# Layer-1 gate product moved from the vector engine to ScalarE and GpSimd, and the second statistics pass rolled into a loop

A Trainium2 kernel in raw Bass, reviewed for correctness before it was run.

## The reference

~~~python
import numpy as np
import jax
import jax.numpy as jnp
def _softmax(x, axis=-1):
    return jax.nn.softmax(x, axis=axis)
def _gelu(x):
    return jax.nn.gelu(x, approximate=True)
def _silu(x):
    return jax.nn.silu(x)
def _sigmoid(x):
    return jax.nn.sigmoid(x)
def _layernorm(x, axis=-1, eps=1e-05):
    m = jnp.mean(x, axis=axis, keepdims=True)
    v = jnp.var(x, axis=axis, keepdims=True)
    return (x - m) / jnp.sqrt(v + eps)
def _scatter_add(tgt, idx, src, axis=0):
    return tgt.at[idx].add(src)
def _segment_sum(src, seg, n):
    return jax.ops.segment_sum(src, seg, n)
kernel_name = 'mk_recurrent_d2_jaxref_r8_0e2e03'
def setup_inputs(seed: int=0):
    np.random.seed(seed)
    _w = jnp.asarray
    def _L0_attn_setup():
        import jax, jax.numpy as jnp
        import numpy as np
        B, N, D, H = (8, 512, 128, 16)
        HD = D // H
        EPS = 1e-05
        key = jax.random.key(seed)
        ks = jax.random.split(key, 18)
        s = 1.0 / np.sqrt(D)
        def lin(k):
            return (jax.random.normal(k, (D, D), jnp.float32) * s, jnp.zeros((D,), jnp.float32))
        Wg_w, Wg_b = lin(ks[0])
        Wr_w, Wr_b = lin(ks[1])
        Wk_w, Wk_b = lin(ks[2])
        Wv_w, Wv_b = lin(ks[3])
        Wo_w, Wo_b = lin(ks[4])
        mg = jax.random.uniform(ks[5], (D,), jnp.float32)
        mr = jax.random.uniform(ks[6], (D,), jnp.float32)
        mk = jax.random.uniform(ks[7], (D,), jnp.float32)
        mv = jax.random.uniform(ks[8], (D,), jnp.float32)
        w = jax.random.normal(ks[9], (H, HD), jnp.float32)
        u = jax.random.normal(ks[10], (H, HD), jnp.float32)
        x = jax.random.normal(ks[11], (B, N, D), jnp.float32)
        return {'x': x, 'Wg_w': Wg_w, 'Wg_b': Wg_b, 'Wr_w': Wr_w, 'Wr_b': Wr_b, 'Wk_w': Wk_w, 'Wk_b': Wk_b, 'Wv_w': Wv_w, 'Wv_b': Wv_b, 'Wo_w': Wo_w, 'Wo_b': Wo_b, 'mg': mg, 'mr': mr, 'mk': mk, 'mv': mv, 'w': w, 'u': u}
    _L0_attn_in = _L0_attn_setup()
    def _L0_ffn_setup():
        import jax, jax.numpy as jnp
        import numpy as np
        HIDDEN = 128
        NUM_EXPERTS = 8
        TOP_K = 2
        B, S = (2, 256)
        key = jax.random.key(seed)
        k1, k2, k3, k4, k5 = jax.random.split(key, 5)
        d, dff, E = (HIDDEN, 4 * HIDDEN, NUM_EXPERTS)
        x = jax.random.normal(k1, (B, S, d), dtype=jnp.float32)
        W1 = jax.random.normal(k2, (E, d, dff), dtype=jnp.float32) * (1.0 / np.sqrt(d))
        b1 = jax.random.normal(k3, (E, dff), dtype=jnp.float32) * 0.01
        W2 = jax.random.normal(k4, (E, dff, d), dtype=jnp.float32) * (1.0 / np.sqrt(dff))
        b2 = jax.random.normal(k5, (E, d), dtype=jnp.float32) * 0.01
        return {'x': x, 'W1': W1, 'b1': b1, 'W2': W2, 'b2': b2}
    _L0_ffn_in = _L0_ffn_setup()
    def _L1_attn_setup():
        import jax, jax.numpy as jnp
        import numpy as np
        N_HEADS = 16
        SCALE = 8.0
        key = jax.random.key(seed)
        k1, k2, k3, k4 = jax.random.split(key, 4)
        b, n, d_model, inner = (8, 256, 128, 128)
        x = jax.random.normal(k1, (b, n, d_model), dtype=jnp.float32)
        Wqkv = jax.random.normal(k2, (3 * inner, d_model), dtype=jnp.float32) * (1.0 / np.sqrt(d_model))
        Wproj = jax.random.normal(k3, (d_model, inner), dtype=jnp.float32) * (1.0 / np.sqrt(inner))
        bproj = jax.random.normal(k4, (d_model,), dtype=jnp.float32) * 0.01
        return {'x': x, 'Wqkv': Wqkv, 'Wproj': Wproj, 'bproj': bproj}
    _L1_attn_in = _L1_attn_setup()
    def _L1_ffn_setup():
        import jax, jax.numpy as jnp
        import numpy as np
        B, S, D, O, E, K = (2, 256, 128, 128, 8, 2)
        key = jax.random.key(seed)
        ks = jax.random.split(key, 6)
        def w(k, shape, fan_in):
            return jax.random.normal(k, shape, jnp.float32) * fan_in ** (-0.5)
        return {'x': jax.random.normal(ks[0], (B, S, D), jnp.float32), 'gate_w': w(ks[1], (E, D), D), 'gate_b': jnp.zeros((E,), jnp.float32), 'w1': w(ks[2], (E, D, O), D), 'b1': jnp.zeros((E, O), jnp.float32), 'w2': w(ks[3], (E, O, O), O), 'b2': jnp.zeros((E, O), jnp.float32), 'w3': w(ks[4], (E, O, O), O), 'b3': jnp.zeros((E, O), jnp.float32)}
    _L1_ffn_in = _L1_ffn_setup()
    _d = {'L0_attn_x': _L0_attn_in['x'], 'L0_attn_Wg_w': _L0_attn_in['Wg_w'], 'L0_attn_Wg_b': _L0_attn_in['Wg_b'], 'L0_attn_Wr_w': _L0_attn_in['Wr_w'], 'L0_attn_Wr_b': _L0_attn_in['Wr_b'], 'L0_attn_Wk_w': _L0_attn_in['Wk_w'], 'L0_attn_Wk_b': _L0_attn_in['Wk_b'], 'L0_attn_Wv_w': _L0_attn_in['Wv_w'], 'L0_attn_Wv_b': _L0_attn_in['Wv_b'], 'L0_attn_Wo_w': _L0_attn_in['Wo_w'], 'L0_attn_Wo_b': _L0_attn_in['Wo_b'], 'L0_attn_mg': _L0_attn_in['mg'], 'L0_attn_mr': _L0_attn_in['mr'], 'L0_attn_mk': _L0_attn_in['mk'], 'L0_attn_mv': _L0_attn_in['mv'], 'L0_attn_w': _L0_attn_in['w'], 'L0_attn_u': _L0_attn_in['u'], 'L0_ffn_W1': _L0_ffn_in['W1'], 'L0_ffn_b1': _L0_ffn_in['b1'], 'L0_ffn_W2': _L0_ffn_in['W2'], 'L0_ffn_b2': _L0_ffn_in['b2'], 'L1_attn_Wqkv': _L1_attn_in['Wqkv'], 'L1_attn_Wproj': _L1_attn_in['Wproj'], 'L1_attn_bproj': _L1_attn_in['bproj'], 'L1_ffn_gate_w': _L1_ffn_in['gate_w'], 'L1_ffn_gate_b': _L1_ffn_in['gate_b'], 'L1_ffn_w1': _L1_ffn_in['w1'], 'L1_ffn_b1': _L1_ffn_in['b1'], 'L1_ffn_w2': _L1_ffn_in['w2'], 'L1_ffn_b2': _L1_ffn_in['b2'], 'L1_ffn_w3': _L1_ffn_in['w3'], 'L1_ffn_b3': _L1_ffn_in['b3']}
    _x0 = _d['L0_attn_x']
    _d['L0_attn_x'] = jax.random.normal(jax.random.fold_in(jax.random.key(seed), 1), (32, 256, 128), dtype=_x0.dtype)
    del _x0
    return _d
def reference(L0_attn_x, L0_attn_Wg_w, L0_attn_Wg_b, L0_attn_Wr_w, L0_attn_Wr_b, L0_attn_Wk_w, L0_attn_Wk_b, L0_attn_Wv_w, L0_attn_Wv_b, L0_attn_Wo_w, L0_attn_Wo_b, L0_attn_mg, L0_attn_mr, L0_attn_mk, L0_attn_mv, L0_attn_w, L0_attn_u, L0_ffn_W1, L0_ffn_b1, L0_ffn_W2, L0_ffn_b2, L1_attn_Wqkv, L1_attn_Wproj, L1_attn_bproj, L1_ffn_gate_w, L1_ffn_gate_b, L1_ffn_w1, L1_ffn_b1, L1_ffn_w2, L1_ffn_b2, L1_ffn_w3, L1_ffn_b3):
    def _L0_attn_ref(x, Wg_w, Wg_b, Wr_w, Wr_b, Wk_w, Wk_b, Wv_w, Wv_b, Wo_w, Wo_b, mg, mr, mk, mv, w, u):
        import jax, jax.numpy as jnp
        import numpy as np
        B, N, D, H = (8, 512, 128, 16)
        HD = D // H
        EPS = 1e-05
        b, n, d = x.shape
        x_shift = jnp.roll(x, shift=1, axis=1)
        def mix(m, W, bias):
            return (m * x + (1.0 - m) * x_shift) @ W.T + bias
        g = mix(mg, Wg_w, Wg_b).reshape(b, n, H, HD)
        r = mix(mr, Wr_w, Wr_b).reshape(b, n, H, HD)
        k = mix(mk, Wk_w, Wk_b).reshape(b, n, H, HD)
        v = mix(mv, Wv_w, Wv_b).reshape(b, n, H, HD)
        kv = k * v
        decay = jnp.exp(-jnp.exp(w))
        kv_t = jnp.swapaxes(kv, 0, 1)
        def step(acc, kvt):
            acc = decay * acc + kvt
            return (acc, acc)
        _, accs = jax.lax.scan(step, jnp.zeros((b, H, HD), x.dtype), kv_t)
        wkv = jnp.swapaxes(accs, 0, 1) + u * kv
        rw = r * wkv
        mean = jnp.mean(rw, axis=-1, keepdims=True)
        var = jnp.var(rw, axis=-1, keepdims=True)
        ln = (rw - mean) * jax.lax.rsqrt(var + EPS)
        out = (jax.nn.sigmoid(g) * ln).reshape(b, n, d)
        return out @ Wo_w.T + Wo_b
    def _L0_ffn_ref(x, W1, b1, W2, b2):
        import jax, jax.numpy as jnp
        import numpy as np
        HIDDEN = 128
        NUM_EXPERTS = 8
        TOP_K = 2
        B, S = (2, 256)
        Bm, Sm, d = x.shape
        E = W1.shape[0]
        x_flat = x.reshape(-1, d)
        h = jnp.mod(x_flat[:, :TOP_K].sum(axis=1).astype(jnp.int32), E)
        sel = jnp.stack([h, jnp.mod(h + 1, E)], axis=1)
        def step(acc, params):
            e, W1e, b1e, W2e, b2e = params
            w = jnp.any(sel == e, axis=1).astype(x.dtype) / TOP_K
            y = jnp.maximum(x_flat @ W1e + b1e, 0.0) @ W2e + b2e
            return (acc + w[:, None] * y, None)
        init = jnp.zeros_like(x_flat)
        out_flat, _ = jax.lax.scan(step, init, (jnp.arange(E), W1, b1, W2, b2))
        return out_flat.reshape(Bm, Sm, d)
    def _L1_attn_ref(x, Wqkv, Wproj, bproj):
        import jax, jax.numpy as jnp
        import numpy as np
        N_HEADS = 16
        SCALE = 8.0
        b, n, _ = x.shape
        qkv = jnp.einsum('bnm,fm->bnf', x, Wqkv)
        qkv = qkv.reshape(b, n, N_HEADS, -1)
        dh = qkv.shape[3] // 3
        q, k, v = (qkv[..., :dh], qkv[..., dh:2 * dh], qkv[..., 2 * dh:])
        scores = jnp.einsum('bnhd,bngd->bnhg', q, k) / SCALE
        attn = jax.nn.softmax(scores, axis=-1)
        out = jnp.einsum('bnhg,bngd->bnhd', attn, v)
        out = out.reshape(b, n, -1)
        return jnp.einsum('bni,mi->bnm', out, Wproj) + bproj
    def _L1_ffn_ref(x, gate_w, gate_b, w1, b1, w2, b2, w3, b3):
        import jax, jax.numpy as jnp
        import numpy as np
        B, S, D, O, E, K = (2, 256, 128, 128, 8, 2)
        probs = jax.nn.softmax(x @ gate_w.T + gate_b, axis=-1)
        _, topi = jax.lax.top_k(probs, K)
        onehot = jax.nn.one_hot(topi, E, dtype=probs.dtype)
        cw = jnp.einsum('bske,bsk->bse', onehot, probs[..., :K])
        out = jnp.zeros(x.shape[:2] + (O,), x.dtype)
        for e in range(E):
            h = jax.nn.relu(x @ w1[e] + b1[e])
            h = jax.nn.relu(h @ w2[e] + b2[e])
            h = h @ w3[e] + b3[e]
            out = out + cw[..., e:e + 1] * h
        return out
    x = L0_attn_x
    xn = _layernorm(x, axis=-1)
    s = _L0_attn_ref(xn, L0_attn_Wg_w, L0_attn_Wg_b, L0_attn_Wr_w, L0_attn_Wr_b, L0_attn_Wk_w, L0_attn_Wk_b, L0_attn_Wv_w, L0_attn_Wv_b, L0_attn_Wo_w, L0_attn_Wo_b, L0_attn_mg, L0_attn_mr, L0_attn_mk, L0_attn_mv, L0_attn_w, L0_attn_u)
    g = _silu(_L0_ffn_ref(xn, L0_ffn_W1, L0_ffn_b1, L0_ffn_W2, L0_ffn_b2))
    x = x + s * g
    xn = _layernorm(x, axis=-1)
    s = _L1_attn_ref(xn, L1_attn_Wqkv, L1_attn_Wproj, L1_attn_bproj)
    g = _silu(_L1_ffn_ref(xn, L1_ffn_gate_w, L1_ffn_gate_b, L1_ffn_w1, L1_ffn_b1, L1_ffn_w2, L1_ffn_b2, L1_ffn_w3, L1_ffn_b3))
    x = x + s * g
    return x
_drawn_inputs = setup_inputs
def setup_inputs(seed=0):
    import zlib
    import numpy as np
    out = dict(_drawn_inputs(seed))
    spreads = {'L0_attn_Wg_b': (0.0, 0.8),
     'L0_attn_Wr_b': (0.0, 0.292),
     'L0_attn_Wk_b': (0.0, 0.1),
     'L0_attn_Wv_b': (0.0, 0.299),
     'L0_attn_Wo_b': (0.0, 0.297),
     'L1_ffn_gate_b': (0.0, 0.8),
     'L1_ffn_b1': (0.0, 0.8),
     'L1_ffn_b2': (0.0, 0.8),
     'L1_ffn_b3': (0.0, 2.0)}
    factors = {'L0_ffn_b1': 8.0,
     'L0_ffn_b2': 8.0,
     'L1_attn_Wqkv': 3.469,
     'L1_attn_Wproj': 3.424,
     'L1_attn_bproj': 48.038,
     'L1_ffn_gate_w': 3.655,
     'L1_ffn_w1': 5.086,
     'L1_ffn_w2': 4.396,
     'L1_ffn_w3': 3.525}
    for name, (base, spread) in spreads.items():
        noise = np.random.default_rng([zlib.crc32(name.encode()), seed]).standard_normal(out[name].shape)
        drawn = base * np.exp(spread * noise) if base else spread * noise
        out[name] = jnp.asarray(drawn.astype(out[name].dtype))
    for name, factor in factors.items():
        out[name] = (out[name] * factor).astype(out[name].dtype)
    return out
~~~

## The kernel before

This version passed the check below.

Parts that the change does not touch are left out, as marked.

~~~python
import concourse.bass as bass
from concourse import mybir
from contextlib import ExitStack
P = 128
TB = 4
NT = TB * P
SEQ = 256
NSEQ = NT // SEQ
H, HD = 16, 8
E = 8
FF = 512
FC = FF // P
EPS = 1e-5
C_MIX = 0
C_BR, C_BK, C_BV, C_U, C_W = 4, 5, 6, 7, 8
C_LB1 = 9
C_LB2 = C_LB1 + E
C_BG = C_LB2 + E
NCOL = C_BG + 1
PE_AV = (2,)
G_, R_, K_, V_ = 0, 1, 2, 3
MIXED = (R_, G_)
RW = P + 1
NU = 6
# ... lines 25 to 46 left out
def two_layers(nc, x, w4, wo, w1b, w2, wqkv, wproj, gate, l1, l2, l3, cols, rows, b2, b3, consts, out):
    fp = mybir.dt.float32
    i32 = mybir.dt.int32
    ALU = mybir.AluOpType
    ACT = mybir.ActivationFunctionType
    X = mybir.AxisListType.X
    ntok = x.shape[0]
    NTILE = ntok // P
    NB = ntok // NT
    NTL = -(-(NTILE + E - 1) // NU) * NU
    NONE = 1 << 24
    WB = FF + FC
    xs = nc.dram_tensor("xs", [NTL * P, RW], fp).ap()
    gs = nc.dram_tensor("gs", [ntok, P], fp).ap()
    ctx = ExitStack()
    with ctx:
        def sb(name, shape, dt=fp):
            return ctx.enter_context(nc.sbuf_tensor(name, shape, dt))
        def bank(name):
            return ctx.enter_context(nc.psum_tensor(name, [P, 512], fp))
        def sem(name):
            return ctx.enter_context(nc.semaphore(name))
        def signal(name, per=1, start=0):
            return Signal(sem(name), per, start)
        x_all = sb("x_all", [P, NTILE, P])
        s_all = sb("s_all", [P, NTILE, P])
        st_all = sb("st_all", [P, NTILE, 6])
        mv_all = sb("mv_all", [P, NTILE, 2])
        rstd_all = sb("rstd_all", [P, NTILE])
# ... lines 76 to 105 left out
        ew = sb("ew", [P, 2])
        ones = sb("ones", [P, SEQ])
        eps1 = sb("eps1", [P, 2])
        WORK = 16384
# ... lines 110 to 156 left out
        S = [part(H * H) for _ in range(2)]
        A = [part(H * H) for _ in range(2)]
        mx = [part(H) for _ in range(2)]
        den, rden = part(TB * H), part(TB * H)
        red = part(P)
        o1, oT1, th1, gy = (part(NT) for _ in range(4))
        y = [part(NT) for _ in range(2)]
        ysc = [part(NT) for _ in range(2)]
# ... lines 165 to 220 left out
        b_xq = signal("b_xq")
        b_lg = signal("b_lg")
        b_lgs = signal("b_lgs")
        b_ex = signal("b_ex")
        b_cw = signal("b_cw")
        b_cwTp = signal("b_cwTp")
        b_cwT = signal("b_cwT")
        b_y0 = signal("b_y0")
        b_yi = signal("b_yi")
        b_qkvp = signal("b_qkvp", TB)
        b_kv = signal("b_kv", TB)
        b_qk = signal("b_qk", TB)
        b_sc = signal("b_sc", TB)
        b_a = signal("b_a", TB)
        b_av = signal("b_av", TB)
        b_avp = signal("b_avp", max(1, len(PE_AV)))
        b_avr = signal("b_avr", max(1, TB - len(PE_AV)))
        b_of = signal("b_of", TB)
        b_oTp = signal("b_oTp")
        b_oT = signal("b_oT")
        b_s = signal("b_s")
        b_h = signal("b_h", 2 * E)
        b_hs = signal("b_hs", 2 * E, 2)
        b_y = signal("b_y", E)
        b_ys = signal("b_ys", E, 1)
        b_ya = signal("b_ya", E, 2)
        b_th = signal("b_th")
        b_gy = signal("b_gy")
        b_sp = signal("b_sp")
        b_sb = signal("b_sb")
        b_fin = signal("b_fin", 1, 1)
        b_out = signal("b_out")
        def hid(n, e, edge=False):
            if n == 1:
                return 1 if edge else 2 * e
            return 2 * e + 3 - edge
        def tiles(i):
            return bass.ds(i * TB, TB)
        def tile_of(i, j):
            return bass.ds(i * TB + j, 1)
        def col(n):
            return cols_sb[:, n:n + 1]
        def byt(ap):
            return ap.rearrange("p (j d) -> p j d", j=TB)
        def byseq(ap):
            return ap.rearrange("p (b t) -> p b t", b=NSEQ)
        def av_summed(t):
            pe = [u for u in range(TB) if u in PE_AV]
            no = [u for u in range(TB) if u not in PE_AV]
            return (b_avp, pe.index(t) + 1) if t in pe else (b_avr, no.index(t) + 1)
        block = ctx.enter_context(nc.Block())
        NX = 4
        CH = NTILE // NX
# ... lines 274 to 276 left out
        NI = NTL // NU
        W_ALL, WB_ALL, WE_ALL = 16 * 8, 16 * 7, 16 * 3
        @block.sync
        def _(sp):
            for c in range(NX):
                sp.dma_start(x_all[:, c * CH:(c + 1) * CH, :], x_v[:, c * CH:(c + 1) * CH, :]).then_inc(x_in[c], 16)
            sp.dma_start(rows_sb[:, :], rows.partition_broadcast(P)).then_inc(w_in, 16)
            sp.dma_start(cols_sb[:, :], cols).then_inc(w_in, 16)
# ... lines 285 to 304 left out
            for u in range(NU):
                sp.dma_start(xsb[u], xs_v[u]).then_inc(e_ld[u], 16)
            with sp.Fori(1, NI) as i:
                for u in range(NU):
                    sp.wait_ge(e_sc[u], i * 16)
                    sp.dma_start(xsb[u], xs_v[bass.ds(i * NU + u, 1)].rearrange("k p r -> (k p) r")).then_inc(e_ld[u], 16)
            for u in range(NU):
                sp.wait_ge(e_sc[u], NI * 16)
            for c in range(NX):
                sp.dma_start(g_all[:, c * CH:(c + 1) * CH, :], g_v[:, c * CH:(c + 1) * CH, :]).then_inc(g_in[c], 16)
            out_v = out.rearrange("(n j p) d -> n p j d", j=TB, p=P)
            with sp.Fori(0, NB) as i:
                sp.wait_ge(b_out.sem, b_out.at(i, 1))
                sp.dma_start(out_v[bass.ds(i, 1)].rearrange("n p j d -> (n p) j d"), obuf[:, :, :]).then_inc(out_done, 16)
            sp.wait_ge(out_done, 16 * (NB + 1))
        @block.gpsimd
        def _(pool):
            pool.sem_inc(b_ya.sem, 2)
            pool.sem_inc(b_fin.sem, 1)
            pool.sem_inc(out_done, 16)
            nc.gpsimd.memset(fill, 0.0)
            nc.gpsimd.iota(tid[:, :], pattern=[[P, NTILE]], base=0, channel_multiplier=1).then_inc(tid_ready, 1)
            nc.gpsimd.drain()
            nc.gpsimd.memset(fill[:, :, P:RW].bitcast(i32), NONE).then_inc(fill_ready, 1)
            pool.wait_ge(fill_done, 16 * (NTL // 9))
            def scatter(n, p):
                pool.wait_ge(a_xn.sem, a_xn.at(n, 1))
                pool.sem_inc(pool_turn, 1)
                for j in range(TB):
                    nc.gpsimd.indirect_dma_start(xs, bass.IndirectOffsetOnAxis(idx[p][:, j:j + 1], 0), xnrow[p][:, j, :], None).then_inc(a_scat[p], 16)
            def add_bias(n):
                pool.wait_ge(a_se.sem, a_se.at(n, 1))
                nc.gpsimd.tensor_tensor(s_all[:, tiles(n), :], s_all[:, tiles(n), :], bo_bc.unsqueeze(1).to_broadcast([P, TB, P]), ALU.add).then_inc(a_bo.sem, 1)
            def differences(n, p, first=False):
                pool.wait_ge(a_xnT.sem, a_xnT.at(n, 1))
                if not first:
                    pool.wait_ge(a_mix.sem, a_mix.at(n, 0))
                nc.gpsimd.tensor_tensor(byseq(diff), xnT[p][:, :, 1:SEQ + 1], xnT[p][:, :, 0:SEQ], ALU.subtract).then_inc(a_d.sem, 1)
            differences(0, 0, first=True)
            scatter(0, 0)
# ... lines 345 to 348 left out
            scatter(3, 1)
            with pool.Fori(0, (NB - 4) // 2) as r:
                for p in (1, 0):
                    i = r * 2 + (2 - p)
# ... lines 353 to 356 left out
            for n in range(NB - 4, NB):
                add_bias(n)
            with pool.Fori(0, NI) as i:
                for u in range(NU):
                    pool.wait_ge(e_g.sem, e_g.at(i * NU + u, 1))
                    pool.sem_inc(pool_turn, 1)
                    nc.gpsimd.indirect_dma_start(gs, bass.IndirectOffsetOnAxis(xsb[u][:, P:RW].bitcast(i32), 0), gout[u], None,
                                                 bounds_check=ntok - 1, oob_is_err=False).then_inc(e_sc[u], 16)
            for c in range(NX):
                pool.wait_ge(sg_ready, c + 1)
                c_ = slice(c * CH, (c + 1) * CH)
                nc.gpsimd.tensor_tensor(x_all[:, c_, :], x_all[:, c_, :], s_all[:, c_, :], ALU.add).then_inc(x1_ready, 1)
            def weigh_v(i, t, first):
                pool.wait_ge(b_a.sem, b_a.at(i, t + 1))
                s_, n = av_summed((t + 2) % TB)
                if t >= 2:
                    pool.wait_ge(s_.sem, s_.at(i, n))
                elif not first:
                    pool.wait_ge(s_.sem, s_.at(i, n - s_.per))
                a_b = A[t % 2].rearrange("p (h g) -> p g h", h=H).unsqueeze(3).to_broadcast([P, H, H, HD])
                v_b = kvs[:, t, :, HD:2 * HD].unsqueeze(2).to_broadcast([P, H, H, HD])
                nc.gpsimd.tensor_tensor(av[t % 2].rearrange("p (g h d) -> p g h d", g=H, h=H), a_b, v_b, ALU.mult).then_inc(b_av.sem, 1)
            def add_expert(i, p, e):
                if e == 0:
                    pool.wait_ge(b_yi.sem, b_yi.at(i, 1))
                else:
                    pool.wait_ge(b_ya.sem, b_ya.at(i, e))
                pool.wait_ge(b_ys.sem, b_ys.at(i, e + 1))
                nc.gpsimd.tensor_tensor(y[p], y[p], ysc[e % 2], ALU.add).then_inc(b_ya.sem, 1)
            def add_x(i):
                pool.wait_ge(b_sp.sem, b_sp.at(i, 1))
                nc.gpsimd.tensor_tensor(byt(sp1), byt(sp1), hbp.unsqueeze(1).to_broadcast([P, TB, P]), ALU.add).then_inc(b_sb.sem, 1)
                pool.wait_ge(b_sb.sem, b_sb.at(i, 1))
                pool.wait_ge(b_gy.sem, b_gy.at(i, 1))
                nc.gpsimd.tensor_tensor(fin, sp1, gy, ALU.mult).then_inc(b_fin.sem, 1)
                pool.wait_ge(b_fin.sem, b_fin.at(i, 1))
                pool.wait_ge(out_done, i * 16 + 16)
                nc.gpsimd.tensor_tensor(obuf[:, :, :], byt(fin), x_all[:, tiles(i), :], ALU.add).then_inc(b_out.sem, 1)
            def layer1(i, p, first=False):
                if not first:
                    add_expert(i - 1, 1 - p, 7)
                weigh_v(i, 0, first)
                add_expert(i, p, 0)
                for t in range(1, TB):
                    add_expert(i, p, 2 * t - 1)
                    weigh_v(i, t, first)
                    add_expert(i, p, 2 * t)
                if not first:
                    add_x(i - 1)
            layer1(0, 0, first=True)
            with pool.Fori(0, (NB - 2) // 2) as r:
                layer1(r * 2 + 1, 1)
                layer1(r * 2 + 2, 0)
            layer1(NB - 1, 1)
            add_expert(NB - 1, 1, 7)
            add_x(NB - 1)
        @block.scalar
        def _(act):
            av_ = nc.scalar.activation
            act.wait_ge(w_in, W_ALL)
            av_(ew[:, 0:1], col(C_W), ACT.Exp).then_inc(act_own, 1)
            act.wait_ge(act_own, 1)
            av_(ew[:, 1:2], ew[:, 0:1], ACT.Exp, scale=-1.0).then_inc(w_decay, 1)
            act.sem_inc(a_se.sem, 1)
            act.sem_inc(b_hs.sem, 2)
            act.sem_inc(b_ys.sem, 1)
            act.wait_ge(var_ready, 1)
            av_(rstd_all[:, :], mv_all[:, :, 1], ACT.Sqrt, bias=eps1[:, 0:1]).then_inc(sd_ready, 1)
            def copy_xnT(n, p):
                act.wait_ge(a_xT.sem, a_xT.at(n, 1))
                tp = banks[0][:, :].rearrange("p (b t) -> p b t", b=NSEQ)
                av_(xnT[p][:, :, 1:SEQ + 1], tp, ACT.Copy)
                av_(xnT[p][:, :, 0:1], tp[:, :, SEQ - 1:SEQ], ACT.Copy).then_inc(a_xnT.sem, 1)
            def values0(n):
                act.wait_ge(a_proj.sem, a_proj.at(n, 1))
                av_(v1, banks[1][:, :], ACT.Identity, bias=col(C_BV)).then_inc(a_v.sem, 1)
            def gate0(n, p):
                act.wait_ge(a_proj.sem, a_proj.at(n, 4))
                av_(th[p], banks[4][:, :], ACT.Tanh, bias=hbg[:, :], scale=0.5).then_inc(a_th.sem, 1)
            def out0(n):
                act.wait_ge(a_s.sem, a_s.at(n, 1))
                av_(s_all[:, tiles(n), :], byt(banks[6][:, :]), ACT.Copy).then_inc(a_se.sem, 1)
            def block0(i, p, first=False, left=3):
                if left >= 2:
                    copy_xnT(i + 2, p)
                act.wait_ge(a_c.sem, a_c.at(i, 1))
                av_(sq, banks[5][:, :], ACT.Square).then_inc(a_sq.sem, 1)
                act.wait_ge(a_vs.sem, a_vs.at(i, 1))
                av_(sd, vs, ACT.Sqrt, bias=eps1[:, 1:2], scale=4.0 / HD).then_inc(a_sd.sem, 1)
                if left >= 1:
                    values0(i + 1)
# ... lines 448 to 456 left out
            block0(0, 0, first=True)
            with act.Fori(0, (NB - 4) // 2) as r:
                for p in (1, 0):
                    block0(r * 2 + (2 - p), p)
# ... lines 461 to 463 left out
            def rows_T(k, b):
                act.wait_ge(e_T.sem, e_T.at(k, 1))
                av_(xsT[b], banks[0][:, b * P:(b + 1) * P], ACT.Copy).then_inc(e_xs.sem, 1)
            def tile0(k, u, first=False, last=False):
                b = u % 2
                act.wait_ge(e_h.sem, e_h.at(k, 1))
                for c in range(FC):
                    r = av_(hs[b][:, c, :], banks[2 + 2 * b][:, c * P:(c + 1) * P], ACT.Relu, bias=wc[b][:, 0, FF + c:FF + c + 1])
                r.then_inc(e_r0.sem, 1)
                if not last:
                    rows_T(k + 2, b)
                if not first:
                    act.wait_ge(e_yv.sem, e_yv.at(k - 1, 1))
                    av_(the[1 - b], ye[1 - b], ACT.Tanh, scale=0.5).then_inc(e_th.sem, 1)
            rows_T(0, 0)
            rows_T(1, 1)
            for u in range(NU):
                tile0(u, u, first=(u == 0))
            with act.Fori(1, NI - 1) as i:
                for u in range(NU):
                    tile0(i * NU + u, u)
            for u in range(NU):
                tile0(NTL - NU + u, u, last=(u >= NU - 2))
            act.wait_ge(e_yv.sem, e_yv.at(NTL - 1, 1))
            av_(the[1], ye[1], ACT.Tanh, scale=0.5).then_inc(e_th.sem, 1)
            act.wait_ge(var2_ready, 1)
            av_(rstd_all[:, :], mv_all[:, :, 1], ACT.Sqrt, bias=eps1[:, 0:1]).then_inc(sd2_ready, 1)
            def normalise1(i, first=False):
                if not first:
                    act.wait_ge(b_xT.sem, b_xT.at(i, 0))
                for j in range(TB):
                    t = tile_of(i, j)
                    r = av_(xn1[:, j, :], x_all[:, t, :], ACT.Identity, scale=rstd_all[:, t], bias=nmr_all[:, t])
                r.then_inc(b_xn.sem, 1)
            def copy_sp(i):
                act.wait_ge(b_s.sem, b_s.at(i, 1))
                act.wait_ge(b_fin.sem, b_fin.at(i, 0))
                av_(sp1, banks[3][:, :], ACT.Copy, scale=0.5).then_inc(b_sp.sem, 1)
            def relu_hidden(i, n, e, edge=False):
                k = hid(n, e, edge)
                act.wait_ge(b_h.sem, b_h.at(i, k))
                av_((h1s, h2s)[n - 1][e % 2][:, :], banks[4 + k % 2][:, :], ACT.Relu,
                    bias=col((C_LB1, C_LB2)[n - 1] + e)).then_inc(b_hs.sem, 1)
            def weigh_expert(i, p, e):
                act.wait_ge(b_y.sem, b_y.at(i, e + 1))
                act.wait_ge(b_ya.sem, b_ya.at(i, e - 1))
                for j in range(TB):
                    r = av_(ysc[e % 2][:, j * P:(j + 1) * P], banks[6][:, j * P:(j + 1) * P], ACT.Copy, scale=cw_[p][:, j, e:e + 1])
                r.then_inc(b_ys.sem, 1)
            def hidden_step(i, e, last=False):
                if e < E - 1:
                    relu_hidden(i, 1, e + 1)
                elif not last:
                    relu_hidden(i + 1, 1, 0)
                relu_hidden(i, 2, e, last)
            def expert_step(i, p, e, first=False, last=False):
                hidden_step(i, e, last)
                if e:
                    weigh_expert(i, p, e - 1)
                elif not first:
                    weigh_expert(i - 1, 1 - p, E - 1)
            def exps(i, t):
                act.wait_ge(b_sc.sem, b_sc.at(i, t + 1))
                av_(A[t % 2], S[t % 2], ACT.Exp, scale=0.125).then_inc(b_a.sem, 1)
            def copy_kv(i, t, first):
                act.wait_ge(b_qkvp.sem, b_qkvp.at(i, t + 1))
                if not first:
                    act.wait_ge(b_av.sem, b_av.at(i, t + 1 - TB))
                av_(kvs[:, t], banks[1 + t % 2][:, 0:3 * P].rearrange("p (h c) -> p h c", h=H)[:, :, HD:3 * HD], ACT.Copy).then_inc(b_kv.sem, 1)
            def copy_xT(i, p):
                act.wait_ge(b_xT.sem, b_xT.at(i, 1))
                av_(xT[p], banks[0][:, :], ACT.Copy).then_inc(b_xq.sem, 1)
            def copy_oT(i):
                act.wait_ge(b_oTp.sem, b_oTp.at(i, 1))
                av_(oT1, banks[0][:, :], ACT.Copy).then_inc(b_oT.sem, 1)
            def tanh1(i, p):
                act.wait_ge(b_ya.sem, b_ya.at(i, E))
                av_(th1, y[p], ACT.Tanh, scale=0.5).then_inc(b_th.sem, 1)
            def start_y(i, p):
                act.wait_ge(b_y0.sem, b_y0.at(i, 1))
                av_(y[p], banks[3][:, :], ACT.Copy).then_inc(b_yi.sem, 1)
            def copy_wT(i):
                act.wait_ge(b_cwTp.sem, b_cwTp.at(i, 1))
                av_(wT[:, :], banks[3][0:E, :], ACT.Copy).then_inc(b_cwT.sem, 1)
            def exp_gate(i):
                act.wait_ge(b_lgs.sem, b_lgs.at(i, 1))
                av_(gw[1], gw[0], ACT.Exp).then_inc(b_ex.sem, 1)
            def layer1(i, p, first=False, last=False):
                copy_kv(i, 1, first)
                expert_step(i, p, 0, first)
                hidden_step(i, 1)
                copy_wT(i)
                weigh_expert(i, p, 0)
                exps(i, 0)
                start_y(i, p)
                copy_kv(i, 2, first)
                expert_step(i, p, 2)
                if not first:
                    tanh1(i - 1, 1 - p)
                    copy_oT(i - 1)
                if not last:
                    normalise1(i + 1)
                exps(i, 1)
                expert_step(i, p, 3)
# ... lines 568 to 587 left out
            layer1(0, 0, first=True)
            with act.Fori(0, (NB - 2) // 2) as r:
                layer1(r * 2 + 1, 1)
                layer1(r * 2 + 2, 0)
# ... lines 592 to 597 left out
        def _(dve):
# ... lines 599 to 603 left out
            v.memset(eps1[:, 1:2], 4 * EPS)
            link(v.memset(ones[:, :], 1.0))
            def stats(c):
                with dve.Fori(c * CH // 8, (c + 1) * CH // 8) as i:
                    for j in range(8):
                        t = bass.ds(i * 8 + j, 1)
                        v.bn_stats(st_all[:, t, :], x_all[:, t, :])
            def mean_var():
                me, qe, mo, qo = (st_all[:, :, n] for n in (1, 2, 4, 5))
                mean, var = mv_all[:, :, 0], mv_all[:, :, 1]
                link(v.tensor_tensor(mean, me, mo, ALU.subtract))
# ... lines 615 to 619 left out
                link(v.tensor_scalar(mean, mean, 0.5, None, ALU.mult))
            for c in range(NX):
                dve.wait_ge(x_in[c], 16)
                stats(c)
            dve.drain()
            mean_var()
# ... lines 626 to 628 left out
            def weights0():
                dve.wait_ge(w_in, W_ALL)
                dve.wait_ge(w_decay, 1)
                v.tensor_scalar(decay[:, :], ones[:, :], ew[:, 1:2], None, ALU.mult)
                v.tensor_scalar(hbg[:, :], col(C_BG), 0.5, None, ALU.mult)
                link(v.tensor_scalar(omm[:, :], cols_sb[:, C_MIX:C_MIX + 4], -1.0, 1.0, ALU.mult, ALU.add))
# ... lines 635 to 643 left out
            def routing():
                wide = [P, NTILE, 2]
                link(v.tensor_tensor(x01, x_all[:, :, 0:2], mv_all[:, :, 0:1].to_broadcast(wide), ALU.subtract))
                link(v.tensor_tensor(x01, x01, rstd_all[:, :].unsqueeze(2).to_broadcast(wide), ALU.mult))
                c_sum, c_abs, c_fl, c_gt, c_sg, c_0 = cls[0:6]
# ... lines 649 to 665 left out
                for c in range(E):
                    last = v.tensor_tensor_scan(cum[:, c, :], ones[:, 0:NTILE], total[:, :, c], 0.0, ALU.mult, ALU.add)
                link(last)
                n_, nt, end, base = ncl
                link(v.tensor_scalar(ncli, cum[:, :, NTILE - 1], float(P - 1), None, ALU.add))
                link(v.tensor_scalar(ncli, ncli, P.bit_length() - 1, None, ALU.logical_shift_right))
                link(v.tensor_copy(nt, ncli))
                link(v.tensor_tensor_scan(end, ones[:, 0:E], nt, 0.0, ALU.mult, ALU.add))
                link(v.tensor_tensor(base, end, nt, ALU.subtract))
                link(v.tensor_scalar(base, base, float(P), None, ALU.mult))
# ... lines 676 to 687 left out
            def rows0(n, p, before):
# ... lines 689 to 693 left out
                for j in range(TB):
                    t = tile_of(n, j)
                    last = v.tensor_scalar(xnrow[p][:, j, 0:P], x_all[:, t, :], mv_all[:, t, 0], rstd_all[:, t], ALU.subtract, ALU.mult)
                last.then_inc(a_xn.sem, 1)
            def kv0(n):
# ... lines 699 to 740 left out
            block0(0, 0, 1, first=True)
            with dve.Fori(0, (NB - 4) // 2) as r:
                own.enter(r, 2 * 5)
                for p in (1, 0):
# ... lines 745 to 748 left out
            def class_weights(k, b):
                c = dve.value_load(tcls[0:1, bass.ds(k, 1)], min_val=0, max_val=E - 1)
                v.tensor_copy(wc[b], w1x[:, bass.ds(c, 2), :]).then_inc(e_wc.sem, 1)
            def outputs0(k, b):
                c = dve.value_load(tcls[0:1, bass.ds(k, 1)], min_val=0, max_val=E - 1)
                dve.wait_ge(e_y.sem, e_y.at(k, 1))
                v.scalar_tensor_tensor(ye[b].unsqueeze(1), banks[6 + b][:, 0:P].unsqueeze(1), 0.5, b2p[:, bass.ds(c, 1), :], ALU.mult, ALU.add).then_inc(e_yv.sem, 1)
            def silu0(k, u):
                b = u % 2
# ... lines 758 to 768 left out
                    dve.wait_ge(e_r0.sem, e_r0.at(k, 1))
                    dve.wait_ge(e_r1.sem, e_r1.at(k, 1))
                    class_weights(k + 2, b)
                if not first:
                    silu0(k - 1, (u - 1) % NU)
            last_biases0()
            dve.wait_ge(we_in, WE_ALL)
            dve.wait_ge(a_se.sem, a_se.at(NB, 0))
            for p in range(2):
                dve.wait_ge(a_scat[p], NB // 2 * 16 * TB)
            class_weights(0, 0)
            class_weights(1, 1)
            for u in range(NU):
                tile0(u, u, first=(u == 0))
            with dve.Fori(1, NI - 1) as i:
                for u in range(NU):
                    tile0(i * NU + u, u)
            for u in range(NU):
                tile0(NTL - NU + u, u, copy=(u < NU - 2))
            outputs0(NTL - 1, 1)
            silu0(NTL - 1, NU - 1)
            dve.wait_ge(a_bo.sem, a_bo.at(NB, 0))
            for c in range(NX):
                c_ = slice(c * CH, (c + 1) * CH)
                dve.wait_ge(g_in[c], 16)
                v.scalar_tensor_tensor(s_all[:, c_, :], s_all[:, c_, :], 0.5, g_all[:, c_, :], ALU.mult, ALU.mult).then_inc(sg_ready, 1)
            for c in range(NX):
                dve.wait_ge(x1_ready, c + 1)
                stats(c)
            dve.drain()
            mean_var()
            dve.sem_inc(var2_ready, 1)
            dve.wait_ge(sd2_ready, 1)
            link(v.reciprocal(rstd_all[:, :], rstd_all[:, :]))
            v.tensor_scalar(hbp[:, :], bp_bc, 0.5, None, ALU.mult)
            v.scalar_tensor_tensor(nmr_all[:, :], mv_all[:, :, 0], -1.0, rstd_all[:, :], ALU.mult, ALU.mult).then_inc(norm_ready, 1)
            own_at = {}
            def product(i, t):
                dve.wait_ge(b_kv.sem, b_kv.at(i, t + 1))
                q_b = banks[1 + t % 2][:, 0:3 * P].rearrange("p (h c) -> p h c", h=H)[:, :, 0:HD].unsqueeze(2).to_broadcast([P, H, H, HD])
                k_b = kvs[:, t, :, 0:HD].unsqueeze(1).to_broadcast([P, H, H, HD])
                v.tensor_tensor(prod.rearrange("p (h g d) -> p h g d", h=H, g=H), q_b, k_b, ALU.mult).then_inc(b_qk.sem, 1)
            def scores(i, t):
                dve.wait_ge(b_qk.sem, b_qk.at(i, t + 1))
                own_at["scores"] = own.add(v.tensor_reduce(S[t % 2], prod.rearrange("p (s d) -> p s d", d=HD), X, ALU.add))
            def maxima(i, t):
                dve.wait_ge(dve_own, own_at["scores"])
                own_at["maxima"] = own.add(v.tensor_reduce(mx[t % 2], S[t % 2].rearrange("p (h g) -> p h g", h=H), X, ALU.max))
            def less_maxima(i, t):
                dve.wait_ge(dve_own, own_at["maxima"])
                s3 = S[t % 2].rearrange("p (h g) -> p h g", h=H)
                v.tensor_tensor(s3, s3, mx[t % 2].unsqueeze(2).to_broadcast([P, H, H]), ALU.subtract).then_inc(b_sc.sem, 1)
            def denominators(i, t):
                dve.wait_ge(b_a.sem, b_a.at(i, t + 1))
                own_at["den"] = own.add(v.tensor_reduce(den[:, t * H:(t + 1) * H], A[t % 2].rearrange("p (h g) -> p h g", h=H), X, ALU.add))
# ... lines 824 to 872 left out
                own_at["s4"] = own.add(v.tensor_tensor(eq, eq, rv, ALU.mult))
            def second_5():
                dve.wait_ge(dve_own, own_at["s4"])
                own_at["s5"] = own.add(v.tensor_reduce(r_, eq, X, ALU.max))
            def second_6():
                dve.wait_ge(dve_own, own_at["s5"])
                own_at["s6"] = own.add(v.tensor_tensor(second, rv, b_(r_), ALU.is_equal))
            def exp_sum():
                own_at["z"] = own.add(v.tensor_reduce(z_, ex, X, ALU.add))
            def inverse_exp_sum():
                dve.wait_ge(dve_own, own_at["z"])
                own_at["z2"] = own.add(v.reciprocal(z2, z_))
            def probabilities():
                dve.wait_ge(dve_own, own_at["z2"])
                own_at["p01"] = own.add(v.tensor_tensor(p01, ex[:, :, 0:2], z2.unsqueeze(2).to_broadcast([P, TB, 2]), ALU.mult))
            def first_weight():
                dve.wait_ge(dve_own, own_at["p01"])
                v.tensor_tensor(first_, first_, b_(p01[:, :, 0]), ALU.mult)
            def second_weight():
                dve.wait_ge(dve_own, own_at["s6"])
                own_at["w"] = own.add(v.tensor_tensor(second, second, b_(p01[:, :, 1]), ALU.mult))
            def expert_weights(i, p, first=False):
                if not first:
                    dve.wait_ge(b_ys.sem, b_ys.at(i, -E))
                dve.wait_ge(dve_own, own_at["w"])
                v.tensor_tensor(cw_[p], first_, second, ALU.add).then_inc(b_cw.sem, 1)
            def gated(i, p):
                dve.wait_ge(b_th.sem, b_th.at(i, 1))
                dve.wait_ge(b_fin.sem, b_fin.at(i, 0))
                v.scalar_tensor_tensor(gy, th1, 1.0, y[p], ALU.add, ALU.mult).then_inc(b_gy.sem, 1)
            def route(i, p, first=False):
                first_1(i)
                first_2()
                first_3()
                second_1(i)
                exp_sum()
                second_2()
                inverse_exp_sum()
                second_3()
                probabilities()
                second_4()
                first_weight()
                second_5()
                second_6()
                second_weight()
                expert_weights(i, p, first)
            def layer1(i, p, first=False, last=False):
                if not first:
                    sum_av(i - 1, 2)
                    heads_out(i - 1, 2)
                product(i, 0)
                if not first:
                    denominators(i - 1, 3)
                scores(i, 0)
                if not first:
                    inverses(i - 1, 3)
                maxima(i, 0)
                less_maxima(i, 0)
                if not first:
                    sum_av(i - 1, 3)
                    heads_out(i - 1, 3)
                product(i, 1)
                denominators(i, 0)
                scores(i, 1)
                inverses(i, 0)
                maxima(i, 1)
                less_maxima(i, 1)
                if not first:
                    dve.wait_ge(b_oTp.sem, b_oTp.at(i - 1, 1))
                sum_av(i, 0)
                heads_out(i, 0)
                product(i, 2)
                denominators(i, 1)
                scores(i, 2)
                inverses(i, 1)
                maxima(i, 2)
                if not first:
                    gated(i - 1, 1 - p)
                less_maxima(i, 2)
                sum_av(i, 1)
                if not last:
                    logits(i + 1)
                heads_out(i, 1)
                if not last:
                    max_logit()
                product(i, 3)
                if not last:
                    less_max_logit()
                denominators(i, 2)
                scores(i, 3)
                if not last:
                    first_1(i + 1)
                maxima(i, 3)
                if not last:
                    first_2()
                less_maxima(i, 3)
                if not last:
                    first_3()
                inverses(i, 2)
                if not last:
                    second_1(i + 1)
                    exp_sum()
                    second_2()
                    inverse_exp_sum()
                    second_3()
                    probabilities()
                    second_4()
                    first_weight()
                    second_5()
                    second_6()
                    second_weight()
                    expert_weights(i + 1, 1 - p, first)
            logits(0)
            max_logit()
            less_max_logit()
            route(0, 0, True)
            layer1(0, 0, first=True)
            with dve.Fori(0, (NB - 2) // 2) as r:
                own.enter(r, 2 * (4 * TB + 15))
                layer1(r * 2 + 1, 1)
                layer1(r * 2 + 2, 0)
            own.leave((NB - 2) // 2)
            layer1(NB - 1, 1, last=True)
            sum_av(NB - 1, 2)
            denominators(NB - 1, 3)
            dve.wait_ge(dve_own, own_at["rden"])
            heads_out(NB - 1, 2)
            inverses(NB - 1, 3)
            sum_av(NB - 1, 3)
            dve.wait_ge(dve_own, own_at["rden"])
            heads_out(NB - 1, 3)
            gated(NB - 1, 1)
        @block.tensor
        def _(pe):
            mm = nc.tensor.matmul
            def tr(src, done, dst=0):
                for j in range(TB):
                    last = nc.tensor.transpose(banks[dst][:, j * P:(j + 1) * P], src[:, j, :], ident[:, :])
                last.then_inc(done.sem, 1)
            def token_major(dst, src, rhs, done):
                for j in range(TB):
                    last = mm(dst[:, j * P:(j + 1) * P], src[:, j * P:(j + 1) * P], rhs, start=True, stop=True)
                last.then_inc(done.sem, 1)
            pe.wait_ge(w_in, W_ALL)
            pe.wait_ge(onehot_ready, 1)
            mm(banks[1][:, :], below[:, :], onehot, start=True, stop=True)
            mm(banks[2][:, :], ones[:, 0:P], onehot, start=True, stop=True).then_inc(counts_done, 1)
            def rows_T0(n, p):
                pe.wait_ge(a_xn.sem, a_xn.at(n, 1))
                tr(xnrow[p][:, :, 0:P], a_xT)
            def project0(n, p, first=False):
                pe.wait_ge(a_xnT.sem, a_xnT.at(n, 1))
                for m, b in ((V_, 1), (K_, 2), (R_, 3), (G_, 4)):
                    dst = banks[b][:, :].rearrange("p (b t) -> p b t", b=NSEQ)
                    if m == G_ and not first:
                        pe.wait_ge(a_th.sem, a_th.at(n, 0))
                    if m in MIXED:
                        pe.wait_ge(a_mix.sem, a_mix.at(n, 1))
# ... lines 1031 to 1056 left out
            block0(0, 0, first=True)
            with pe.Fori(0, (NB - 4) // 2) as r:
                for p in (1, 0):
                    block0(r * 2 + (2 - p), p)
# ... lines 1061 to 1075 left out
            def out0(k, u):
                b = u % 2
                cl = pe.value_load(tcls[0:1, bass.ds(k, 1)], min_val=0, max_val=E - 1)
                pe.wait_ge(e_yv.sem, e_yv.at(k, -1))
                for e in range(2):
                    pe.wait_ge((e_r0, e_r1)[e].sem, (e_r0, e_r1)[e].at(k, 1))
                    for c in range(FC):
                        n = e * FC + c
                        last = mm(banks[6 + b][:, 0:P], hs[b][:, n, :], w2x[:, bass.ds(cl + e, 1), c, :],
                                  start=(n == 0), stop=(n == 2 * FC - 1))
                last.then_inc(e_y.sem, 1)
# ... lines 1087 to 1097 left out
            for u in range(NU):
                tile0(u, u, 1)
            with pe.Fori(1, NI - 1) as i:
                for u in range(NU):
                    tile0(i * NU + u, u, i + 1)
# ... lines 1103 to 1196 left out
            layer1(0, 0, first=True)
            with pe.Fori(0, (NB - 2) // 2) as r:
                layer1(r * 2 + 1, 1)
                layer1(r * 2 + 2, 0)
# ... lines 1201 to 1205 left out
def kernel(**inputs):
    import numpy as _np
    import concourse.bacc as _bacc
    from concourse import mybir as _mybir
    from concourse.bass_utils import run_bass_kernel_spmd as _run
    a = {k: _np.asarray(v) for k, v in inputs.items()}
    x = a["L0_attn_x"]
# ... lines 1213 to 1240 left out
    args = [nc.dram_tensor("in_" + n, v.shape, _mybir.dt.from_np(v.dtype), kind="ExternalInput").ap() for n, v in arrays.items()]
    out = nc.dram_tensor("out_0", arrays["x"].shape, _mybir.dt.float32, kind="ExternalOutput").ap()
# ... lines 1243 to 1246 left out
~~~

## The change

The change takes load off the vector engine in the layer-1 pipeline. The gate product `(tanh + 1) * y`, formerly one `scalar_tensor_tensor` on that engine, is split. ScalarE adds the one to `th1` in place, after a wait on a new semaphore `b_tt`, and GpSimd multiplies by `y[p]` at the head of `add_x`. The second-layer LayerNorm statistics become one runtime loop over the `NX` chunks with `CH` unrolled `bn_stats` per trip.

~~~diff
--- before.py
+++ after.py
@@ -243,8 +243,9 @@
         b_hs = signal("b_hs", 2 * E, 2)
         b_y = signal("b_y", E)
         b_ys = signal("b_ys", E, 1)
         b_ya = signal("b_ya", E, 2)
+        b_tt = signal("b_tt")
         b_th = signal("b_th")
         b_gy = signal("b_gy")
         b_sp = signal("b_sp")
         b_sb = signal("b_sb")
@@ -382,13 +383,15 @@
                 else:
                     pool.wait_ge(b_ya.sem, b_ya.at(i, e))
                 pool.wait_ge(b_ys.sem, b_ys.at(i, e + 1))
                 nc.gpsimd.tensor_tensor(y[p], y[p], ysc[e % 2], ALU.add).then_inc(b_ya.sem, 1)
-            def add_x(i):
+            def add_x(i, p):
+                pool.wait_ge(b_th.sem, b_th.at(i, 1))
+                nc.gpsimd.tensor_tensor(gy, th1, y[p], ALU.mult).then_inc(b_gy.sem, 1)
                 pool.wait_ge(b_sp.sem, b_sp.at(i, 1))
                 nc.gpsimd.tensor_tensor(byt(sp1), byt(sp1), hbp.unsqueeze(1).to_broadcast([P, TB, P]), ALU.add).then_inc(b_sb.sem, 1)
+                pool.wait_ge(b_gy.sem, b_gy.at(i, 1))
                 pool.wait_ge(b_sb.sem, b_sb.at(i, 1))
-                pool.wait_ge(b_gy.sem, b_gy.at(i, 1))
                 nc.gpsimd.tensor_tensor(fin, sp1, gy, ALU.mult).then_inc(b_fin.sem, 1)
                 pool.wait_ge(b_fin.sem, b_fin.at(i, 1))
                 pool.wait_ge(out_done, i * 16 + 16)
                 nc.gpsimd.tensor_tensor(obuf[:, :, :], byt(fin), x_all[:, tiles(i), :], ALU.add).then_inc(b_out.sem, 1)
@@ -401,16 +404,16 @@
                     add_expert(i, p, 2 * t - 1)
                     weigh_v(i, t, first)
                     add_expert(i, p, 2 * t)
                 if not first:
-                    add_x(i - 1)
+                    add_x(i - 1, 1 - p)
             layer1(0, 0, first=True)
             with pool.Fori(0, (NB - 2) // 2) as r:
                 layer1(r * 2 + 1, 1)
                 layer1(r * 2 + 2, 0)
             layer1(NB - 1, 1)
             add_expert(NB - 1, 1, 7)
-            add_x(NB - 1)
+            add_x(NB - 1, 1)
         @block.scalar
         def _(act):
             av_ = nc.scalar.activation
             act.wait_ge(w_in, W_ALL)
@@ -537,9 +540,11 @@
                 act.wait_ge(b_oTp.sem, b_oTp.at(i, 1))
                 av_(oT1, banks[0][:, :], ACT.Copy).then_inc(b_oT.sem, 1)
             def tanh1(i, p):
                 act.wait_ge(b_ya.sem, b_ya.at(i, E))
-                av_(th1, y[p], ACT.Tanh, scale=0.5).then_inc(b_th.sem, 1)
+                av_(th1, y[p], ACT.Tanh, scale=0.5).then_inc(b_tt.sem, 1)
+                act.wait_ge(b_tt.sem, b_tt.at(i, 1))
+                av_(th1, th1, ACT.Identity, bias=ones[:, 0:1]).then_inc(b_th.sem, 1)
             def start_y(i, p):
                 act.wait_ge(b_y0.sem, b_y0.at(i, 1))
                 av_(y[p], banks[3][:, :], ACT.Copy).then_inc(b_yi.sem, 1)
             def copy_wT(i):
@@ -791,11 +796,13 @@
             for c in range(NX):
                 c_ = slice(c * CH, (c + 1) * CH)
                 dve.wait_ge(g_in[c], 16)
                 v.scalar_tensor_tensor(s_all[:, c_, :], s_all[:, c_, :], 0.5, g_all[:, c_, :], ALU.mult, ALU.mult).then_inc(sg_ready, 1)
-            for c in range(NX):
+            with dve.Fori(0, NX) as c:
                 dve.wait_ge(x1_ready, c + 1)
-                stats(c)
+                for j in range(CH):
+                    t = bass.ds(c * CH + j, 1)
+                    v.bn_stats(st_all[:, t, :], x_all[:, t, :])
             dve.drain()
             mean_var()
             dve.sem_inc(var2_ready, 1)
             dve.wait_ge(sd2_ready, 1)
@@ -895,12 +902,8 @@
                 if not first:
                     dve.wait_ge(b_ys.sem, b_ys.at(i, -E))
                 dve.wait_ge(dve_own, own_at["w"])
                 v.tensor_tensor(cw_[p], first_, second, ALU.add).then_inc(b_cw.sem, 1)
-            def gated(i, p):
-                dve.wait_ge(b_th.sem, b_th.at(i, 1))
-                dve.wait_ge(b_fin.sem, b_fin.at(i, 0))
-                v.scalar_tensor_tensor(gy, th1, 1.0, y[p], ALU.add, ALU.mult).then_inc(b_gy.sem, 1)
             def route(i, p, first=False):
                 first_1(i)
                 first_2()
                 first_3()
@@ -945,10 +948,8 @@
                 denominators(i, 1)
                 scores(i, 2)
                 inverses(i, 1)
                 maxima(i, 2)
-                if not first:
-                    gated(i - 1, 1 - p)
                 less_maxima(i, 2)
                 sum_av(i, 1)
                 if not last:
                     logits(i + 1)
@@ -1000,9 +1001,8 @@
             inverses(NB - 1, 3)
             sum_av(NB - 1, 3)
             dve.wait_ge(dve_own, own_at["rden"])
             heads_out(NB - 1, 3)
-            gated(NB - 1, 1)
         @block.tensor
         def _(pe):
             mm = nc.tensor.matmul
             def tr(src, done, dst=0):
~~~

## The check

The check is the build for the chip, then a run in the instruction-level simulator with its race detector on. The run must end, and the outputs must be finite and agree with the reference within bounds. The ways it can end:

A. it passes
B. a data race: two accesses to the same memory (SBUF, PSUM or DRAM) that nothing orders, a PSUM bank conflict among them
C. a semaphore race: a wait that different increments can meet, or an increment or clear that is not ordered with a wait and can change what the wait sees
D. deadlock or hang: instructions wait on each other for ever, whether the build finds the cycle, the simulator stops, or the run times out
E. NaN or inf turns up in an output or on the way
F. wrong values: finite, but they differ from the reference by more than the check allows
G. a read of memory that was never written or still holds another tile's data, or an access out of bounds
H. the build refuses the kernel: no space, an operand or instruction that the hardware rules do not allow, or a check of the builder such as low-precision accumulation
I. the chip stops the program with an error

## The review, before the run

Sizes: 8192 tokens, so `NTILE` = 64, `NB` = 16 and `CH` = 16. The waits fit `at(i, n)` = start + per·i + n.

**Statistics loop.** `dve.wait_ge(x1_ready, c + 1)` runs for c = 0..3 against four Pool increments. `bass.ds(c * CH + j, 1)` covers tiles 0..63 once each. Register values in waits and slices are already used elsewhere. The drain before `mean_var()` stays. Safe.

**`ones` as bias.** DVE fills it at the start. ACT has waited on `var_ready` long before layer 1, as it did for `eps1`. Shape [P,1], fp32. Safe.

**`th1`.** The in-place add waits on `b_tt.at(i, 1)`, and Pool reads after `b_th`. The next writer, `tanh1(i)`, waits on `b_ya.at(i, E)`, which is `add_expert(i, 7)`. Pool issues that after `add_x(i - 1)`, which has waited on `b_gy`. Ordered.

**`gy`, `sp1`, `fin`.** `gy` is now written and read on Pool, with `b_gy` before `fin` and `b_fin.at(i, 1)` before the next `add_x`. `copy_sp` still waits on `b_fin.at(i, 0)`. Safe.

**Counts.** `b_tt`, `b_th` and `b_gy` each rise once per block. `gated` never used `own.add`, so `own.enter(r, 2 * (4 * TB + 15))` stays right.

**Deadlock.** `tanh1(i-1)` needs `add_expert(i-1, 7)`, the first Pool step of `layer1(i)`. The product that needs `b_th` is the last. No cycle.

**Numerics.** Same formula, fp32. Safe.

**`y[p]`, the doubtful buffer.** It has two slots, so `start_y(i, p)` on ACT overwrites what block i-2 used. The last reader of block i-2 is now `tensor_tensor(gy, th1, y[p], ALU.mult)` on Pool, at the end of Pool's `layer1(i-1)`, after `add_expert(i-1, 6)`.

`start_y` itself waits only on `b_y0.at(i, 1)`. Before the change the reader was `gated(i-2)` on DVE, in its `layer1(i-1)`. It preceded `expert_weights(i)` in DVE order, and `b_cw`, the transpose, `copy_wT`, `b_cwT` and `b_y0` carried that order to `start_y`. Moving the read to Pool drops that chain.

What ACT knows of Pool when it reaches `start_y(i, p)`:
- `copy_kv(i, 1)`: `b_av.at(i, -2)`, so `weigh_v(i-1, 1)`.
- `weigh_expert(i-1, 7)`: adds of block i-1 through expert 5.
- `weigh_expert(i, 0)`: `b_ya.at(i, -1)` = 8i + 1. Less the initial 2 that is 8i - 1 adds, so through `add_expert(i-1, 6)`. The `gy` product comes just after it.
- `exps(i, 0)`: `b_sc(i, 1)`. DVE has then passed `heads_out(i-1, 2)`, so `weigh_v(i-1, 2)` at most.

The first wait that would cover the product is `weigh_expert(i, 1)`, needing `add_expert(i-1, 7)`. It sits in `expert_step(i, p, 2)`, after `start_y`. `copy_sp(i-1)`, which waits for `fin(i-2)`, must follow `copy_oT(i-1)`, also after `start_y`. In the visible code the other waits on `b_fin` and `b_gy` are Pool's own. PE's path to `b_y0` rests on `b_cw(i)` and ACT signals. The unseen PE and ACT lines would need a wait on a later Pool event to close this, and the old design needed none.

The first pair is i = 2: `start_y(2, 0)` writes `y[0]` while the product of block 0 may still read it. Timing may often favour Pool, since the product follows `add_expert(i-1, 6)` at once while ACT still has `weigh_expert(i, 0)` and `exps(i, 0)` ahead. That is luck, not order, and a happens-before detector would report it. If it stayed unseen the values would probably be right.

Least trusted place: `start_y(i, p)` against the new Pool read of `y[p]`.

A 0.17, B 0.74, C 0.02, D 0.02, E 0.01, F 0.02, G 0.01, H 0.01, I 0.00
Forecast: B

## The result

The version failed with a data race.

~~~text
RaceCondition: Single-core race (core 0)
WRITE(work) without proper synchronization with prior op READ(work) which is Pool instruction #204, but this WRITE is only synchronized with Pool instructions through #203.
Prior Instruction I-509 :  PL TensorTensor wait:S[b_th]>=R[Pool_tmp_439] out=[dt.float32@work_set+11552:[[16384, 128], [1, 512]]] in=[dt.float32@work_set+11040:[[16384, 128], [1, 512]], dt.float32@work_set+12064:[[16384, 128], [1, 512]]] op=AluOpType.mult  update:S[b_gy]++1
Current Instruction I-1473 : ACT Activation wait:S[b_y0]>=R[Activation_tmp_1347] out=[dt.float32@work_set+12064:[[16384, 128], [1, 512]]] in=[dt.float32@bank3_set:[[512, 128], [1, 512]], 0, 1, 0] func=ActivationFunctionType.Copy  update:S[b_yi]++1
~~~

## The repair

A later version passed the same check. Against the failing version:

~~~diff
--- before.py
+++ after.py
@@ -240,19 +240,19 @@
         b_oT = signal("b_oT")
         b_s = signal("b_s")
         b_h = signal("b_h", 2 * E)
         b_hs = signal("b_hs", 2 * E, 2)
         b_y = signal("b_y", E)
         b_ys = signal("b_ys", E, 1)
         b_ya = signal("b_ya", E, 2)
         b_tt = signal("b_tt")
         b_th = signal("b_th")
-        b_gy = signal("b_gy")
+        b_gy = signal("b_gy", 1, 1)
         b_sp = signal("b_sp")
         b_sb = signal("b_sb")
         b_fin = signal("b_fin", 1, 1)
         b_out = signal("b_out")
         def hid(n, e, edge=False):
             if n == 1:
                 return 1 if edge else 2 * e
             return 2 * e + 3 - edge
         def tiles(i):
@@ -316,18 +316,19 @@
             out_v = out.rearrange("(n j p) d -> n p j d", j=TB, p=P)
             with sp.Fori(0, NB) as i:
                 sp.wait_ge(b_out.sem, b_out.at(i, 1))
                 sp.dma_start(out_v[bass.ds(i, 1)].rearrange("n p j d -> (n p) j d"), obuf[:, :, :]).then_inc(out_done, 16)
             sp.wait_ge(out_done, 16 * (NB + 1))
         @block.gpsimd
         def _(pool):
             pool.sem_inc(b_ya.sem, 2)
             pool.sem_inc(b_fin.sem, 1)
+            pool.sem_inc(b_gy.sem, 1)
             pool.sem_inc(out_done, 16)
             nc.gpsimd.memset(fill, 0.0)
             nc.gpsimd.iota(tid[:, :], pattern=[[P, NTILE]], base=0, channel_multiplier=1).then_inc(tid_ready, 1)
             nc.gpsimd.drain()
             nc.gpsimd.memset(fill[:, :, P:RW].bitcast(i32), NONE).then_inc(fill_ready, 1)
             pool.wait_ge(fill_done, 16 * (NTL // 9))
             def scatter(n, p):
                 pool.wait_ge(a_xn.sem, a_xn.at(n, 1))
                 pool.sem_inc(pool_turn, 1)
@@ -535,38 +536,41 @@
                 av_(kvs[:, t], banks[1 + t % 2][:, 0:3 * P].rearrange("p (h c) -> p h c", h=H)[:, :, HD:3 * HD], ACT.Copy).then_inc(b_kv.sem, 1)
             def copy_xT(i, p):
                 act.wait_ge(b_xT.sem, b_xT.at(i, 1))
                 av_(xT[p], banks[0][:, :], ACT.Copy).then_inc(b_xq.sem, 1)
             def copy_oT(i):
                 act.wait_ge(b_oTp.sem, b_oTp.at(i, 1))
                 av_(oT1, banks[0][:, :], ACT.Copy).then_inc(b_oT.sem, 1)
             def tanh1(i, p):
                 act.wait_ge(b_ya.sem, b_ya.at(i, E))
+                act.wait_ge(b_gy.sem, b_gy.at(i, 0))
                 av_(th1, y[p], ACT.Tanh, scale=0.5).then_inc(b_tt.sem, 1)
                 act.wait_ge(b_tt.sem, b_tt.at(i, 1))
                 av_(th1, th1, ACT.Identity, bias=ones[:, 0:1]).then_inc(b_th.sem, 1)
-            def start_y(i, p):
+            def start_y(i, p, first):
                 act.wait_ge(b_y0.sem, b_y0.at(i, 1))
+                if not first:
+                    act.wait_ge(b_gy.sem, b_gy.at(i - 1, 0))
                 av_(y[p], banks[3][:, :], ACT.Copy).then_inc(b_yi.sem, 1)
             def copy_wT(i):
                 act.wait_ge(b_cwTp.sem, b_cwTp.at(i, 1))
                 av_(wT[:, :], banks[3][0:E, :], ACT.Copy).then_inc(b_cwT.sem, 1)
             def exp_gate(i):
                 act.wait_ge(b_lgs.sem, b_lgs.at(i, 1))
                 av_(gw[1], gw[0], ACT.Exp).then_inc(b_ex.sem, 1)
             def layer1(i, p, first=False, last=False):
                 copy_kv(i, 1, first)
                 expert_step(i, p, 0, first)
                 hidden_step(i, 1)
                 copy_wT(i)
                 weigh_expert(i, p, 0)
                 exps(i, 0)
-                start_y(i, p)
+                start_y(i, p, first)
                 copy_kv(i, 2, first)
                 expert_step(i, p, 2)
                 if not first:
                     tanh1(i - 1, 1 - p)
                     copy_oT(i - 1)
                 if not last:
                     normalise1(i + 1)
                 exps(i, 1)
                 expert_step(i, p, 3)
~~~

## Which parts matter

Each of these was run through the same check:

- only the part of the repair at lines 249 to 249 (from `b_gy = signal("b_gy")`) of the failing version: failed with a data race, as before
- only the part of the repair at lines 325 to 325 (from `pool.sem_inc(out_done, 16)`) of the failing version: failed with a data race, as before
- only the part of the repair at lines 544 to 544 (from `av_(th1, y[p], ACT.Tanh, scale=0.5).then_inc(b_tt.sem, 1)`) of the failing version: failed with a data race, as before
- the repair without its part at lines 249 to 249 (from `b_gy = signal("b_gy")`) of the failing version: failed with a data race, as before
- the repair without its part at lines 325 to 325 (from `pool.sem_inc(out_done, 16)`) of the failing version: deadlocked ("DeadlockException: Deadlock detected! / simulate(): machine quiescent with 13 timeline(s) still parked — deadlock: /   core 0 I-1216: parked on SemWait { wait: SyncWait { sync_type: semaphore, id: 204, ant_name: Some("b_gy"), wait_mode: sem_ge_reg, wait_value: None, wait_reg: Some("Activation_tmp_1157") }, receive_overhead_ns: 8 }")
- the repair without its part at lines 544 to 544 (from `av_(th1, y[p], ACT.Tanh, scale=0.5).then_inc(b_tt.sem, 1)`) of the failing version: passed the check

## Why

**The fault.** `add_x` gained a new reader of `y[p]` on Pool: `nc.gpsimd.tensor_tensor(gy, th1, y[p], ALU.mult).then_inc(b_gy.sem, 1)`. The next writer of that slot is `start_y` on ACT, two blocks later. It waited only for `b_y0`.

The message names these two. From the `part(NT)` order, `th1`, `gy` and `y[0]` sit 512 apart. The prior instruction reads 11040 and 12064 and writes 11552, so it is the product. The current one copies `bank3_set` to 12064, so it is `start_y` on `y[0]`.

**Why the order stops one short.** Before `start_y(i, p)`, ACT runs `weigh_expert(i, p, 0)`, which waits for `b_ya.at(i, -1)`. With start 2 and 8 per block that is 8i + 1, or 8i - 1 adds, the last being `add_expert(i-1, 6)`. Pool's next instruction after that add is the product for block i-2. This fits "only synchronized with Pool instructions through #203" against #204.

The earliest such pair by the code is block 0's product and `start_y(2, 0)`. The message does not name the trip.

**What was lost.** `gated(i-2)` used to read `y[p]` on DVE before `expert_weights(i)`. The signals `b_cw`, `b_cwTp`, `b_cwT` and `b_y0` then led to `start_y`. The PE steps of that chain are partly left out. The version before the change passed.

**The repair.** The curing line is `act.wait_ge(b_gy.sem, b_gy.at(i - 1, 0))` in `start_y`. With start 1 it waits for i. The initial increment plus the products of blocks 0 to i-2 give exactly i. For i = 1 the initial increment alone meets it. This is real ordering, since the product's completion raises `b_gy`.

`signal("b_gy", 1, 1)` and `pool.sem_inc(b_gy.sem, 1)` are a matched pair that only shifts the base:
- **Without the new start value**, the run raced. The waits then count the extra increment as a product, so `start_y` is released one product early. Pool's own `b_gy.at(i, 1)` is also met early. The run does not print which pair it reported.
- **Without the extra increment**, the run deadlocked on an ACT wait for `b_gy`. In ACT order `start_y(1, 1)` comes before `tanh1(0, 0)`. By the code, `start_y(1, 1)` is the first to park, wanting 1 while the count is 0. The holder is Pool's block 0 product. It waits for `b_th`, which `tanh1(0, 0)` would raise behind the parked wait.

The wait added in `tanh1` is not needed: the repair without it passed. `tanh1(i)` already waits for `add_expert(i, 7)`, which Pool issues after the product for block i-1. Alone, that part did not help.

No run took out the `start_y` wait alone or kept it alone. Its role follows from the other runs and the arithmetic. By the same arithmetic, that wait with the old start 0 and no extra increment asks for i - 1 products, blocks 0 to i-2. So it should suffice with its `first` guard (not run).

**Not involved.** The rolled statistics loop, `b_tt`, and the in-place add with `ones[:, 0:1]` as bias all remain unchanged in the version that passed.

**Not settled.** The report shows missing order. It does not show that the simulated times overlapped or that any value was wrong.

## On a chip

It could do harm: the Trainium skill's page "Trainium Architecture — The Big Picture" says engines run in parallel, synchronise only through semaphores, and that unsynchronised access to the same memory is a real hazard. If ACT reached `start_y` before Pool had read all of `y[p]`, `gy` could silently mix the new block's seed into the old block's product. By the code Pool has a head start, so many runs might come out right; no chip run is shown.

## The review in hindsight

The review was right, in both the letter and the pair of instructions. The deciding step was to list what ACT knows of Pool on reaching `start_y(i, p)`, with numbers: "8i - 1 adds, so through `add_expert(i-1, 6)`. The `gy` product comes just after it." The tool's #203 against #204 shows the same one-instruction gap, and the address in the message is `y[0]`, as the predicted pair `start_y(2, 0)` and block 0's product requires.

It also asked what had ordered the old reader, and found that the chain through `b_cw` and `b_y0` started on DVE and so did not follow the read to Pool. It noted that unseen PE and ACT lines could have closed the gap, and it kept 0.17 on a pass.

Its finding that `th1` was already ordered follows from the code and agrees with the repair passing without the added wait in `tanh1`, though in that run the `start_y(i, p)` wait ahead of `tanh1(i - 1, 1 - p)` asks for the same products. No real flaw shows in it.

## What to carry to other kernels

When an operation moves to another engine, list every buffer it reads and find the next writer of each. A slot may have been protected only by the old engine's program order plus a later signal from that engine, and that protection does not move along. Work out the last instruction of the new engine that the writer's waits cover; here it was one short. If a semaphore gets a start offset, change the declared start and the initial increment together: with the rest of the repair in place, the increment without the start raced, and the start without the increment deadlocked.
